# A change to a kernel

A Trainium2 kernel in Tile for eight cores. Each change is traced through the code before it is run; then its result is given, and at the end why.

## The inputs

From the reference program:

~~~python
kernel_name = 'mk_adj_resnorm_d2_adj_r2_dde396'
_drawn_inputs = setup_float32
def setup_float32(seed: int=0):
    np.random.seed(seed)
    _w = jnp.asarray
    def _rec_inputs():
        import jax
        import jax.numpy as jnp
        _gk = jax.random.key(0)
        x = -0.0005207 + 1.001 * jax.random.normal(jax.random.fold_in(_gk, 1), (8192, 128), jnp.float32)
        _a = jax.random.bernoulli(jax.random.fold_in(_gk, 2), 0.000488281, (8192, 8192))
        _a = jnp.logical_or(_a, jnp.eye(8192, dtype=bool))
        _af = _a.astype(jnp.float32)
        _af = _af * jax.random.uniform(jax.random.fold_in(_gk, 3), (8192, 8192), jnp.float32, 0.05, 1)
        adj = _af
        return (x, adj)
    x, adj = _rec_inputs()
    def _L0_gnn_setup():
        import jax, jax.numpy as jnp
        import numpy as np
        ALPHA = 0.1
        N, F = (8192, 128)
        key = jax.random.key(0)
        k1, k2, k3 = jax.random.split(key, 3)
        x = jax.random.normal(k1, (N, F), dtype=jnp.float32)
        adj = jax.random.uniform(k2, (N, N), dtype=jnp.float32)
        h = jax.random.normal(k3, (N, F), dtype=jnp.float32)
        return {'x': x, 'adj': adj, 'h': h}
    _L0_gnn_all = _L0_gnn_setup()
    _L0_gnn_in = {k: v for k, v in _L0_gnn_all.items() if k in ('h',)}
    del _L0_gnn_all
    def _L1_gnn_setup():
        import jax, jax.numpy as jnp
        import numpy as np
        N, IN_DIM, OUT_DIM = (4096, 128, 128)
        key = jax.random.key(0)
        k1, k2, k3, k4 = jax.random.split(key, 4)
        X = jax.random.normal(k1, (N, IN_DIM), dtype=jnp.float32)
        A = jax.random.uniform(k2, (N, N), dtype=jnp.float32)
        bound = 1.0 / np.sqrt(IN_DIM)
        W = jax.random.uniform(k3, (OUT_DIM, IN_DIM), minval=-bound, maxval=bound, dtype=jnp.float32)
        b = jax.random.uniform(k4, (OUT_DIM,), minval=-bound, maxval=bound, dtype=jnp.float32)
        return {'X': X, 'A': A, 'W': W, 'b': b}
    _L1_gnn_all = _L1_gnn_setup()
    _L1_gnn_in = {k: v for k, v in _L1_gnn_all.items() if k in ('W', 'b')}
    del _L1_gnn_all
    return {'x': x, 'adj': adj, 'L0_gnn_h': _L0_gnn_in['h'], 'L1_gnn_W': _L1_gnn_in['W'], 'L1_gnn_b': _L1_gnn_in['b']}
def setup_float32(seed=0):
    import zlib
    import numpy as np
    out = dict(_drawn_inputs(seed))
    spreads = {}
    factors = {}
    for name, (base, spread) in spreads.items():
        noise = np.random.default_rng([zlib.crc32(name.encode()), seed]).standard_normal(out[name].shape)
        drawn = base * np.exp(spread * noise) if base else spread * noise
        out[name] = jnp.asarray(drawn.astype(out[name].dtype))
    for name, factor in factors.items():
        out[name] = (out[name] * factor).astype(out[name].dtype)
    return out
def setup_inputs():
    return {k: jnp.asarray(v).astype(jnp.bfloat16) for k, v in setup_float32(0).items()}
~~~

## The kernel

This version passes the check below.

~~~python
import concourse.bass as bass
from concourse import mybir
from concourse.masks import make_identity
BF = mybir.dt.bfloat16
F32 = mybir.dt.float32
ACT = mybir.ActivationFunctionType
ALU = mybir.AluOpType
ENG = mybir.EngineType
NG = 8
XP = 130
def input_shard_spec():
    rows = (("core_a", "core_b", "hbm"), None)
    return {"adj": rows, "L0_gnn_h": rows}
def kernel(tc, ins, outs):
    nc = tc.nc
    x, adj, h = ins["x"], ins["adj"], ins["L0_gnn_h"]
    W, b = ins["L1_gnn_W"], ins["L1_gnn_b"]
    out = outs[0]
    pid = nc.sync.partition_id()
    groups = [list(range(8))]
    with (
        tc.sbuf_pool(name="big", bufs=1) as big,
        tc.sbuf_pool(name="stage", bufs=3) as stp,
        tc.sbuf_pool(name="small", bufs=2) as sm,
        tc.psum_pool(name="ps1", bufs=2) as ps1,
        tc.psum_pool(name="pst", bufs=1) as pst,
        tc.psum_pool(name="ps2", bufs=1) as ps2,
    ):
        adjT = [big.tile([128, 32, 32, 4, 2], BF, name=f"adjT{g}") for g in range(NG - 1)]
        xraw = big.tile([128, 64, 128], BF, name="xraw", tag="v")
        xa = big.tile([128, 64, XP], BF, name="xa", tag="u")
        res0 = big.tile([128, NG, 128], F32, name="res0")
        xo = big.tile([128, NG, 128], BF, name="xo")
        ho = big.tile([128, NG, 128], BF, name="ho")
        res = [big.tile([128, 128], F32, name=f"res{g}") for g in range(NG)]
        zsend = [big.tile([128, 128], BF, name=f"zs{g}") for g in range(NG)]
        zall = [big.tile([128, 8, 128], BF, name=f"zall{g}") for g in range(NG)]
        ofin = [big.tile([128, 2, 128], BF, name=f"ofin{k}") for k in range(NG // 2)]
        dinv = big.tile([128, NG], F32, name="dinv")
        ident = big.tile([128, 128], BF, name="ident")
        wT = big.tile([128, 128], BF, name="wT")
        bb = big.tile([128, 128], BF, name="bb")
        epsb = big.tile([128, 1], F32, name="epsb")
        oneb = big.tile([128, 1], F32, name="oneb")
        av = adj.rearrange("(q t g) (R h l) -> g h R q t l", t=4, q=32, g=8, R=8, h=2)
        xv = x.rearrange("(R h w e) f -> R w h (e f)", R=8, h=2, w=16)
        nc.vector.memset(xa[:, :, 128:129], 1.0)
        nc.vector.memset(epsb[:], 1e-5)
        nc.vector.memset(oneb[:], 1.0)
        warm = sm.tile([128, 1], F32, name="warm")
        nc.scalar.activation(warm[:], oneb[:], ACT.Sqrt, bias=epsb[:])
        make_identity(nc, ident[:])
        nc.gpsimd.dma_start(out=bb[:], in_=b[:].partition_broadcast(128))
        wsb = sm.tile([128, 128], BF, name="wsb")
        nc.gpsimd.dma_start(out=wsb[:], in_=W[:, :])
        pacc = [ps2.tile([128, 2, 128], F32, name=f"pacc{k}") for k in range(4)]
        def load(g, hh):
            st = stp.tile([128, 4, 2, 512], BF, name="st")
            for R in range(8):
                a, r = R // 2, R % 2
                nc.sync.dma_start(out=st[32 * a : 32 * a + 32, :, r], in_=av[g, hh, R])
            return st
        def flip(g, hh, st):
            w = st[:].rearrange("P t r l -> P (t r l)").bitcast(F32).rearrange("P (t p k) -> P t k p", t=4, k=16)
            d = adjT[g][:].rearrange("P k q t o -> P (k q t o)").bitcast(F32).rearrange("P (k q t) -> P t k q", t=4, q=32)
            for c in range(2):
                nc.vector.transpose(d[:, :, 16 * hh + 8 * c : 16 * hh + 8 * c + 8], w[:, :, 8 * c : 8 * c + 8])
        def blk(g, s):
            return adjT[g][:, s // 2, :, :, s % 2].rearrange("P q t -> P (q t)")
        def own_load(g0, g1):
            xr = x[bass.ds(pid * 1024, 1024), :].rearrange("(m g) f -> m g f", g=8)
            nc.sync.dma_start(out=xo[:, g0:g1], in_=xr[:, g0:g1])
            nc.sync.dma_start(out=ho[:, g0:g1], in_=h.rearrange("(m g) f -> m g f", g=8)[:, g0:g1])
        def own_res(g0, g1):
            nc.vector.scalar_tensor_tensor(
                res0[:, g0:g1], ho[:, g0:g1], 0.1, xo[:, g0:g1], op0=ALU.mult, op1=ALU.add)
        def pass1(g, between={}):
            p1 = ps1.tile([128, 132], F32, name="p1")
            for s in range(64):
                if s in between:
                    between[s]()
                nc.tensor.matmul(p1[:, 0:129], blk(g, s), xa[:, s, 0:129], start=(s == 0), stop=(s == 63))
            return p1
        def ln1(g, p1):
            t1 = sm.tile([128, 128], F32, name="t1")
            nc.vector.scalar_tensor_tensor(t1[:], p1[:, 0:128], 0.9, res0[:, g], op0=ALU.mult, op1=ALU.add)
            sd = sm.tile([128, 2], F32, name="sd")
            st6 = sm.tile([128, 6], F32, name="st6")
            mv = sm.tile([128, 2], F32, name="mv")
            nc.scalar.activation(sd[:, 1:2], p1[:, 128:129], ACT.Sqrt, bias=oneb[:])
            nc.vector.bn_stats(st6[:], t1[:])
            nc.vector.bn_aggr(mv[:], st6[:])
            nc.scalar.activation(sd[:, 0:1], mv[:, 1:2], ACT.Sqrt, bias=epsb[:])
            rs = sm.tile([128, 2], F32, name="rs")
            nc.vector.reciprocal(rs[:], sd[:])
            y = sm.tile([128, 128], F32, name="y")
            nc.vector.tensor_scalar(y[:], t1[:], mv[:, 0:1], rs[:, 0:1], op0=ALU.subtract, op1=ALU.mult)
            z = sm.tile([128, 128], BF, name="z")
            nc.scalar.activation(z[:], y[:], ACT.Copy, scale=rs[:, 1:2])
            nc.gpsimd.tensor_copy(dinv[:, g : g + 1], rs[:, 1:2])
            nc.gpsimd.tensor_tensor(res[g][:], y[:], bb[:], op=ALU.add)
            return z
        def ztrans(z):
            pT = pst.tile([128, 128], BF, name="pT")
            nc.tensor.transpose(pT[:], z[:], ident[:])
            zT = sm.tile([128, 128], BF, name="zT")
            nc.scalar.copy(zT[:], pT[:])
            return zT
        def zsend_all(g, zT):
            pz = pst.tile([128, 128], F32, name="pz")
            nc.tensor.matmul(pz[:], zT[:], wT[:], start=True, stop=True)
            nc.scalar.copy(zsend[g][:], pz[:])
            inc = 0
            for hh in range(2):
                inc += cx.remote_dma_broadcast_einops(
                    zall[g][:, 4 * hh : 4 * hh + 4], zsend[g][64 * hh : 64 * hh + 64], remote_sem=cx.sems[g],
                    repeat="R (w v) f -> S (R w) v f", sizes={"v": 4})
            cx.wait_inc(cx.sems[g], inc, acquire=[zall[g][:]])
        def keep_warm(n):
            for _ in range(n):
                nc.tensor.matmul(pacc[3][:, 0, :], ident[:], ident[:], start=True, stop=True)
        cnt = [0] * NG
        done = set()
        def emit(i, j):
            acc = pacc[i % 4][:, i // 4, :]
            done.add((i, j))
            cnt[i] += 1
            if cnt[i] == NG:
                nc.tensor.matmul(acc, ident[:], zsend[i][:], start=False, stop=False, skip_group_check=True)
            for u in range(8):
                nc.tensor.matmul(acc, blk(i, 32 * (u // 4) + 8 * (u % 4) + j), zall[j][:, u, :],
                                 start=(cnt[i] == 1 and i < 4 and u == 0), stop=(cnt[i] == NG and u == 7),
                                 skip_group_check=True)
        def fin(i):
            acc = pacc[i % 4][:, i // 4, :]
            t2 = sm.tile([128, 128], F32, name="t2")
            nc.vector.scalar_tensor_tensor(t2[:], acc, dinv[:, i : i + 1], res[i][:], op0=ALU.mult, op1=ALU.add)
            st6 = sm.tile([128, 6], F32, name="st6b")
            mv = sm.tile([128, 2], F32, name="mvb")
            nc.vector.bn_stats(st6[:], t2[:])
            nc.vector.bn_aggr(mv[:], st6[:])
            s2 = sm.tile([128, 1], F32, name="s2")
            nc.scalar.activation(s2[:], mv[:, 1:2], ACT.Sqrt, bias=epsb[:])
            r2 = sm.tile([128, 1], F32, name="r2")
            nc.vector.reciprocal(r2[:], s2[:])
            nc.vector.tensor_scalar(ofin[i // 2][:, i % 2], t2[:], mv[:, 0:1], r2[:], op0=ALU.subtract, op1=ALU.mult)
        def fill(g, n):
            if g < NG:
                cand = sorted(((i, j) for j in range(g) for i in range(g + 1) if (i, j) not in done), key=lambda c: (c[1] == g - 1, c))
            else:
                cand = [(i, j) for i in range(NG) for j in range(NG - 1) if (i, j) not in done]
            for i, j in cand[:n]:
                emit(i, j)
        with tc.manual_schedule(engines={ENG.PE, ENG.DVE, ENG.SP}):
            pw = pst.tile([128, 128], BF, name="pT")
            nc.tensor.transpose(pw[:], wsb[:], ident[:])
            nc.scalar.copy(wT[:], pw[:])
            with tc.collective(replica_groups=groups, shared_outs=[z[:] for z in zall], sems=NG) as cx:
                flip(0, 0, load(0, 0))
                for R in range(8):
                    nc.sync.dma_start(
                        out=xraw[16 * R : 16 * R + 16].rearrange("w (h e) f -> w h (e f)", h=2), in_=xv[R])
                for c in range(8):
                    if c in (1, 3, 4, 6, 7):
                        nc.vector.tensor_copy(xa[:, 8 * c : 8 * c + 8, 0:128], xraw[:, 8 * c : 8 * c + 8])
                    else:
                        nc.scalar.copy(xa[:, 8 * c : 8 * c + 8, 0:128], xraw[:, 8 * c : 8 * c + 8])
                flip(0, 1, load(0, 1))
                adjT.append(big.tile([128, 32, 32, 4, 2], BF, name="adjT7", tag="v"))
                own_load(0, 3)
                own_res(0, 3)
                between = {}
                for g in range(NG):
                    p1 = pass1(g, between)
                    hold = {}
                    if g < 3:
                        hold["z"] = ln1(g, p1)
                    if g + 1 < NG:
                        flip(g + 1, 0, load(g + 1, 0))
                    if g >= 3:
                        hold["z"] = ln1(g, p1)
                    if g + 1 < NG:
                        flip(g + 1, 1, load(g + 1, 1))
                    if g == 2:
                        own_load(3, NG)
                        own_res(3, NG)
                    fill(g, 5)
                    def tr(hold=hold):
                        hold["zT"] = ztrans(hold["z"])
                    def snd(g=g, hold=hold):
                        zsend_all(g, hold["zT"])
                    between = {}
                    if g < 2:
                        tr()
                        snd()
                    elif g + 1 < NG:
                        between = {4: tr, 14: snd}
                    if g == 0:
                        keep_warm(8)
                tr()
                fill(NG - 1, 1)
                snd()
            oall = big.tile([128, NG // 2, 8, 2, 128], BF, name="oall", tag="u")
            ov = out.rearrange("(R m k g) f -> k m R (g f)", R=8, k=4, g=2)
            with tc.collective(replica_groups=groups, shared_outs=[oall[:]], sems=NG // 2 + 1) as cx:
                fill(NG, 5)
                for i in range(NG):
                    for j in range(NG):
                        if (i, j) not in done:
                            emit(i, j)
                    fin(i)
                    e = i // 2
                    if i == NG - 2 or i == NG - 1:
                        o = i % 2
                        sem = cx.sems[e + o]
                        inc = cx.remote_dma_broadcast_einops(
                            oall[:, e, :, o], ofin[e][:, o], remote_sem=sem, repeat="R p f -> S p R f")
                        cx.wait_inc(sem, inc, acquire=[oall[:, e, :, o]])
                    elif i % 2 == 1:
                        inc = cx.remote_dma_broadcast_einops(
                            oall[:, e], ofin[e][:], remote_sem=cx.sems[e], repeat="R p g f -> S p R g f")
                        cx.wait_inc(cx.sems[e], inc, acquire=[oall[:, e]])
                    if i % 2 == 1:
                        nc.sync.dma_start(out=ov[e], in_=oall[:, e].rearrange("m R g f -> m R (g f)"))
~~~

## The check

Each version is built for the chip and then run in the instruction-level simulator with its race detector on. The run must end, and the outputs must be finite and agree with the reference within bounds. A version can fail by a data race, a semaphore race, a deadlock, NaN or inf, wrong values, a read of memory that it has not written, or a refusal by the build. The simulator fills memory that was never written with NaN and refuses most reads of bytes that still belong to an earlier tile. Tile gives a tile its slot at its first write; tiles of one tag take their slots in the order in which the code first writes them, while other ready work may be reordered; a deadlock over slots is found when the kernel is built.

## Change 1, to the kernel above

~~~diff
--- before.py
+++ after.py
@@ -29,14 +29,14 @@
         adjT = [big.tile([128, 32, 32, 4, 2], BF, name=f"adjT{g}") for g in range(NG - 1)]
         xraw = big.tile([128, 64, 128], BF, name="xraw", tag="v")
         xa = big.tile([128, 64, XP], BF, name="xa", tag="u")
-        res0 = big.tile([128, NG, 128], F32, name="res0")
+        resx = big.tile([128, NG, 128], F32, name="resx")
         xo = big.tile([128, NG, 128], BF, name="xo")
         ho = big.tile([128, NG, 128], BF, name="ho")
         res = [big.tile([128, 128], F32, name=f"res{g}") for g in range(NG)]
         zsend = [big.tile([128, 128], BF, name=f"zs{g}") for g in range(NG)]
         zall = [big.tile([128, 8, 128], BF, name=f"zall{g}") for g in range(NG)]
         ofin = [big.tile([128, 2, 128], BF, name=f"ofin{k}") for k in range(NG // 2)]
-        dinv = big.tile([128, NG], F32, name="dinv")
+        rsd = [big.tile([128, 2], F32, name=f"rsd{g}") for g in range(NG)]
         ident = big.tile([128, 128], BF, name="ident")
         wT = big.tile([128, 128], BF, name="wT")
         bb = big.tile([128, 128], BF, name="bb")
@@ -54,17 +54,23 @@
         wsb = sm.tile([128, 128], BF, name="wsb")
         nc.gpsimd.dma_start(out=wsb[:], in_=W[:, :])
         pacc = [ps2.tile([128, 2, 128], F32, name=f"pacc{k}") for k in range(4)]
-        def load(g, hh):
-            st = stp.tile([128, 4, 2, 512], BF, name="st")
+        stages = {}
+        def load(n):
+            if n >= 2 * NG:
+                return
+            g, hh = divmod(n, 2)
+            st = stages[n] = stp.tile([128, 4, 2, 512], BF, name="st")
             for R in range(8):
                 a, r = R // 2, R % 2
-                nc.sync.dma_start(out=st[32 * a : 32 * a + 32, :, r], in_=av[g, hh, R])
-            return st
-        def flip(g, hh, st):
-            w = st[:].rearrange("P t r l -> P (t r l)").bitcast(F32).rearrange("P (t p k) -> P t k p", t=4, k=16)
+                eng = nc.gpsimd if r else nc.sync
+                eng.dma_start(out=st[32 * a : 32 * a + 32, :, r], in_=av[g, hh, R])
+        def flip(n, parts=(0, 1)):
+            g, hh = divmod(n, 2)
+            w = stages[n][:].rearrange("P t r l -> P (t r l)").bitcast(F32).rearrange("P (t p k) -> P t k p", t=4, k=16)
             d = adjT[g][:].rearrange("P k q t o -> P (k q t o)").bitcast(F32).rearrange("P (k q t) -> P t k q", t=4, q=32)
-            for c in range(2):
-                nc.vector.transpose(d[:, :, 16 * hh + 8 * c : 16 * hh + 8 * c + 8], w[:, :, 8 * c : 8 * c + 8])
+            for c in parts:
+                k0 = 16 * hh + 8 * c
+                nc.vector.transpose(d[:, :, k0 : k0 + 8], w[:, :, 8 * c : 8 * c + 8])
         def blk(g, s):
             return adjT[g][:, s // 2, :, :, s % 2].rearrange("P q t -> P (q t)")
         def own_load(g0, g1):
@@ -73,7 +79,7 @@
             nc.sync.dma_start(out=ho[:, g0:g1], in_=h.rearrange("(m g) f -> m g f", g=8)[:, g0:g1])
         def own_res(g0, g1):
             nc.vector.scalar_tensor_tensor(
-                res0[:, g0:g1], ho[:, g0:g1], 0.1, xo[:, g0:g1], op0=ALU.mult, op1=ALU.add)
+                resx[:, g0:g1], ho[:, g0:g1], 0.1, xo[:, g0:g1], op0=ALU.mult, op1=ALU.add)
         def pass1(g, between={}):
             p1 = ps1.tile([128, 132], F32, name="p1")
             for s in range(64):
@@ -81,9 +87,9 @@
                     between[s]()
                 nc.tensor.matmul(p1[:, 0:129], blk(g, s), xa[:, s, 0:129], start=(s == 0), stop=(s == 63))
             return p1
-        def ln1(g, p1):
+        def ln1(g, p1, mid=None):
             t1 = sm.tile([128, 128], F32, name="t1")
-            nc.vector.scalar_tensor_tensor(t1[:], p1[:, 0:128], 0.9, res0[:, g], op0=ALU.mult, op1=ALU.add)
+            nc.vector.scalar_tensor_tensor(t1[:], p1[:, 0:128], 0.9, resx[:, g], op0=ALU.mult, op1=ALU.add)
             sd = sm.tile([128, 2], F32, name="sd")
             st6 = sm.tile([128, 6], F32, name="st6")
             mv = sm.tile([128, 2], F32, name="mv")
@@ -91,22 +97,22 @@
             nc.vector.bn_stats(st6[:], t1[:])
             nc.vector.bn_aggr(mv[:], st6[:])
             nc.scalar.activation(sd[:, 0:1], mv[:, 1:2], ACT.Sqrt, bias=epsb[:])
-            rs = sm.tile([128, 2], F32, name="rs")
+            if mid is not None:
+                mid()
+            rs = rsd[g]
             nc.vector.reciprocal(rs[:], sd[:])
             y = sm.tile([128, 128], F32, name="y")
             nc.vector.tensor_scalar(y[:], t1[:], mv[:, 0:1], rs[:, 0:1], op0=ALU.subtract, op1=ALU.mult)
             z = sm.tile([128, 128], BF, name="z")
             nc.scalar.activation(z[:], y[:], ACT.Copy, scale=rs[:, 1:2])
-            nc.gpsimd.tensor_copy(dinv[:, g : g + 1], rs[:, 1:2])
-            nc.gpsimd.tensor_tensor(res[g][:], y[:], bb[:], op=ALU.add)
-            return z
+            return z, y
         def ztrans(z):
             pT = pst.tile([128, 128], BF, name="pT")
             nc.tensor.transpose(pT[:], z[:], ident[:])
             zT = sm.tile([128, 128], BF, name="zT")
             nc.scalar.copy(zT[:], pT[:])
             return zT
-        def zsend_all(g, zT):
+        def zsend_all(g, zT, y):
             pz = pst.tile([128, 128], F32, name="pz")
             nc.tensor.matmul(pz[:], zT[:], wT[:], start=True, stop=True)
             nc.scalar.copy(zsend[g][:], pz[:])
@@ -116,6 +122,10 @@
                     zall[g][:, 4 * hh : 4 * hh + 4], zsend[g][64 * hh : 64 * hh + 64], remote_sem=cx.sems[g],
                     repeat="R (w v) f -> S (R w) v f", sizes={"v": 4})
             cx.wait_inc(cx.sems[g], inc, acquire=[zall[g][:]])
+            nc.gpsimd.tensor_tensor(res[g][:], y[:], bb[:], op=ALU.add)
+            own = sm.tile([128, 128], F32, name="own")
+            nc.gpsimd.tensor_scalar(own[:], zsend[g][:], rsd[g][:, 1:2], 0.0, op0=ALU.mult, op1=ALU.add)
+            nc.gpsimd.tensor_tensor(res[g][:], res[g][:], own[:], op=ALU.add)
         def keep_warm(n):
             for _ in range(n):
                 nc.tensor.matmul(pacc[3][:, 0, :], ident[:], ident[:], start=True, stop=True)
@@ -125,8 +135,6 @@
             acc = pacc[i % 4][:, i // 4, :]
             done.add((i, j))
             cnt[i] += 1
-            if cnt[i] == NG:
-                nc.tensor.matmul(acc, ident[:], zsend[i][:], start=False, stop=False, skip_group_check=True)
             for u in range(8):
                 nc.tensor.matmul(acc, blk(i, 32 * (u // 4) + 8 * (u % 4) + j), zall[j][:, u, :],
                                  start=(cnt[i] == 1 and i < 4 and u == 0), stop=(cnt[i] == NG and u == 7),
@@ -134,7 +142,7 @@
         def fin(i):
             acc = pacc[i % 4][:, i // 4, :]
             t2 = sm.tile([128, 128], F32, name="t2")
-            nc.vector.scalar_tensor_tensor(t2[:], acc, dinv[:, i : i + 1], res[i][:], op0=ALU.mult, op1=ALU.add)
+            nc.vector.scalar_tensor_tensor(t2[:], acc, rsd[i][:, 1:2], res[i][:], op0=ALU.mult, op1=ALU.add)
             st6 = sm.tile([128, 6], F32, name="st6b")
             mv = sm.tile([128, 2], F32, name="mvb")
             nc.vector.bn_stats(st6[:], t2[:])
@@ -151,52 +159,70 @@
                 cand = [(i, j) for i in range(NG) for j in range(NG - 1) if (i, j) not in done]
             for i, j in cand[:n]:
                 emit(i, j)
-        with tc.manual_schedule(engines={ENG.PE, ENG.DVE, ENG.SP}):
+        with tc.manual_schedule(engines={ENG.PE, ENG.DVE, ENG.SP, ENG.Pool}):
             pw = pst.tile([128, 128], BF, name="pT")
             nc.tensor.transpose(pw[:], wsb[:], ident[:])
             nc.scalar.copy(wT[:], pw[:])
             with tc.collective(replica_groups=groups, shared_outs=[z[:] for z in zall], sems=NG) as cx:
-                flip(0, 0, load(0, 0))
                 for R in range(8):
                     nc.sync.dma_start(
                         out=xraw[16 * R : 16 * R + 16].rearrange("w (h e) f -> w h (e f)", h=2), in_=xv[R])
+                load(0)
+                load(1)
+                own_load(0, 3)
+                load(2)
                 for c in range(8):
-                    if c in (1, 3, 4, 6, 7):
+                    if c in (1, 2, 4, 6, 7):
                         nc.vector.tensor_copy(xa[:, 8 * c : 8 * c + 8, 0:128], xraw[:, 8 * c : 8 * c + 8])
                     else:
                         nc.scalar.copy(xa[:, 8 * c : 8 * c + 8, 0:128], xraw[:, 8 * c : 8 * c + 8])
-                flip(0, 1, load(0, 1))
                 adjT.append(big.tile([128, 32, 32, 4, 2], BF, name="adjT7", tag="v"))
-                own_load(0, 3)
+                for n in range(2):
+                    flip(n)
+                    load(n + 3)
                 own_res(0, 3)
+                for c in (0, 1, 2, 3):
+                    for _ in range(8):
+                        nc.tensor.matmul(pacc[3][:, 0, :], ident[:], xa[:, 8 * c, 0:128], start=True, stop=True)
                 between = {}
                 for g in range(NG):
                     p1 = pass1(g, between)
+                    n = 2 * g + 2
                     hold = {}
+                    if g >= 3 and g + 1 < NG:
+                        flip(n)
+                        load(n + 3)
+                        if g == 3:
+                            own_res(3, NG)
+                    mid = (lambda: flip(n, (0,))) if g == 0 else None
+                    hold["z"], hold["y"] = ln1(g, p1, mid)
+                    def tr(hold=hold):
+                        hold["zT"] = ztrans(hold["z"])
+                    def snd(g=g, n=n, hold=hold):
+                        zsend_all(g, hold["zT"], hold["y"])
+                        if g >= 2:
+                            load(n + 4)
                     if g < 3:
-                        hold["z"] = ln1(g, p1)
+                        flip(n, (1,) if g == 0 else (0, 1))
+                        if g == 2:
+                            load(n + 3)
                     if g + 1 < NG:
-                        flip(g + 1, 0, load(g + 1, 0))
-                    if g >= 3:
-                        hold["z"] = ln1(g, p1)
-                    if g + 1 < NG:
-                        flip(g + 1, 1, load(g + 1, 1))
+                        flip(n + 1)
                     if g == 2:
                         own_load(3, NG)
-                        own_res(3, NG)
+                    if g == 0:
+                        keep_warm(22)
                     fill(g, 5)
-                    def tr(hold=hold):
-                        hold["zT"] = ztrans(hold["z"])
-                    def snd(g=g, hold=hold):
-                        zsend_all(g, hold["zT"])
+                    if g == 1:
+                        keep_warm(8)
                     between = {}
                     if g < 2:
                         tr()
                         snd()
+                        load(n + 3)
+                        load(n + 4)
                     elif g + 1 < NG:
-                        between = {4: tr, 14: snd}
-                    if g == 0:
-                        keep_warm(8)
+                        between = {4: tr, 14: snd} if g < 3 else {8: tr, 18: snd}
                 tr()
                 fill(NG - 1, 1)
                 snd()
~~~

### Trace

1. The hunks in order.
- `res0` becomes `resx`, same shape. `dinv` [128,8] becomes eight `rsd{g}` [128,2] F32 tiles.
- `load(n)`/`flip(n, parts)` are indexed by half-group, with tiles kept in `stages`. Odd R loads go out on gpsimd. Tag `st`, 3 slots.
- `ln1` gains `mid`, writes `rsd[g]`, returns `z, y`, and loses two Pool ops.
- `zsend_all` takes `y` and gains three Pool ops and tag `own`.
- `emit` loses the identity matmul. `fin` reads `rsd[i][:, 1:2]`.
- The main loop is reordered: Pool joins `manual_schedule`, warm-up matmuls read `xa` and write `pacc[3]`, and loads, flips and `own_res` move.

2. Names. `res0`, `dinv` and the `rs` tile have no reader left: `own_res` and `ln1` use `resx`, and `fin` uses `rsd`. `hold["y"]` is set by `hold["z"], hold["y"] = ln1(g, p1, mid)` before any `snd`. The `mid` lambda captures `n` late, but `ln1` calls it in the same trip, so n=2. `snd` binds `n=n`, so running it inside the next `pass1` keeps the old n.

3. Is every half loaded once and before its flip?
- Start: loads 0, 1, 2; flip 0, load 3; flip 1, load 4.
- g=0 (n=2): flip(2,(0,)) in `mid`, flip(2,(1,)), flip 3, then loads 5 and 6.
- g=1 (n=4): flips 4, 5; loads 7, 8.
- g=2 (n=6): flip 6, load 9, flip 7; load 10 comes in `snd` at s=14 of pass1(3).
- g=3 (n=8): flip 8, load 11, flip 9; load 12 in pass1(4).
- g=4: flip 10, load 13, flip 11; load 14 in pass1(5).
- g=5: flip 12, load 15, flip 13; load 16 returns at once.
- g=6: flips 14, 15; loads 17 and 18 return. At g=7, n=16, there is no flip and load 20 returns.

All sixteen halves are covered, and each flip's `stages[n]` exists.

4. Can the 3 stage slots deadlock? Load n needs flip n-3 complete. Load 3 follows flip 0, load 5 both parts of flip 2, load 6 flip 3, load 9 flip 6, load 10 flip 7, load 12 flip 9, load 15 flip 12. Each freeing flip is written earlier and needs an older load. First writes run in n order.

5. Can Pool's in-order queue close a cycle?
- Pool carries loads 0–4, then `snd(0)`'s three ops, then loads 5 and 6, and so on. Those ops need `zsend[0]`, `y` and `rsd[0]`, which come from ln1(0), `ztrans` and the `pz` matmul.
- Before them DVE holds only flips 0–3, and PE only pass1(0) and the keep-warm matmuls. None needs load 5.
- For the middle trip, load 10 follows `snd(2)`, whose z comes from ln1(2), written before flips 6 and 7. Flip 10 first appears at g=4.
- The engine of `cx.wait_inc` is not printed. If it is Pool, every core's send for g is written before its wait for g and needs no later group's data, so no ring forms.

6. `y` has 2 slots and now lives until the Pool add in `zsend_all`. ln1(g+2) reuses the slot of g. `snd(g)` is written during g or in pass1(g+1), so before ln1(g+2). `own` is written and read on Pool in order, one per group.

7. Algebra. The old form was (acc + zsend)·dinv + y + bb. The new one is acc·rsd + (y + bb + zsend·rsd). Column 1 of `rsd[g]` is the reciprocal of `sd[:, 1:2]`, the value `dinv` held. The values agree up to fp32 rounding.

8. The Pool operands are all SBUF: bf16 `zsend`, fp32 `y`, a [128,1] fp32 scalar, an immediate and bf16 `bb`. The Trainium skill bars GPSIMD from PSUM. The add that rereads `res[g]` and `own` depends on tracked tiles, so Tile inserts the waits, and each core touches its own partitions.

9. The gpsimd loads copy bf16 to bf16 as [32, 4, 512] with the leading dimension on partitions, so there is no cast or transpose. The two queues fill disjoint r halves. The flip depends on all eight DMAs.

10. PSUM bits. Does a `start=True` warm-up clear live sums in `pacc[3]`? The `xa` matmuls and `keep_warm(22)` precede any `emit`, since fill(0) is empty. fill(1) emits (0,0) and (1,0), in `pacc[0]` and `pacc[1]`, and `keep_warm(8)` follows. Row 3 first appears in fill(3) as (3,0), whose `start` clears the bank. Row 7 comes later, at fill(7), with no start, onto clear bits. The removed identity matmul ran at `cnt == NG`, so it never carried `start`, and `stop` still falls on u=7. Bank count is unchanged at 2+2+4=8.

11. Reads of moved data. The warm-up reads `xa[:, 8*c, 0:128]` for c=0..3, and all eight copies precede it. `own_res(3, NG)` runs at g=3 after `own_load(3, NG)` at g=2 and before ln1(3) reads `resx[:, 3]`. fill(3) reads up to zall[2], whose send is in pass1(3). adjT7's first write is flip 14, long after `xraw`'s copies.

12. Space in bytes per partition, with narrow tiles padded to 32.
- adjT 114688, v 16384, u 16640, resx 4096, xo and ho 4096, res 4096, zsend 2048, zall 16384, ofin 2048, rsd 256, ident/wT/bb 768, epsb/oneb 64: 181568.
- Stage 3×8192 = 24576: 206144.
- Small, per buffer: warm 32, wsb 256, t1 512, sd/st6/mv 96, y 512, z 256, zT 256, own 512, t2 512, st6b/mvb/s2/r2 128 = 3072. Twice is 6144: 212288.

The Trainium skill gives about 208 KiB usable. That leaves about 500 bytes; the earlier version left 1888. It fits on the printed tiles, though any unseen reservation between those figures would refuse it.

13. Weighing. No ordering or value fault was found. The riskiest new access is Pool's late read of `y` and `zsend[g]`, closed by the two `y` slots and by `snd(g)` preceding ln1(g+2). The residual risks are the margin of about 500 bytes and the unprinted engine of the collective's waits. A pass is expected; a refusal for space is the likeliest failure.

Verdict before the run: it passes the check (chance of passing: 81 in 100).

### Result

The version passed the check.

## Why change 1 passed

A near version deadlocked:

~~~text
concourse.bass_interp.DeadlockException: Deadlock detected!
Tile res0_126 (needed by I-407, InstTensorTensor from kernel.py::125) is waiting for a slot of tag 'res0' (without tag= or offset=, a tile's tag is its name) of pool 'big' (bufs=1); all of that tag's slots are held by res0_123.
Tile st_559 (needed by I-560, InstDMACopy from kernel.py::66) is waiting for a slot of tag 'st' (without tag= or offset=, a tile's tag is its name) of pool 'stage' (bufs=3); all of that tag's slots are held by st_411, st_420, st_550.
If the tiles on a line above must be live at the same time, raise bufs= for their tag or give some of them another tag.
[cut]
~~~

From that version to this one:

~~~diff
--- before.py
+++ after.py
@@ -30,5 +30,5 @@
         xraw = big.tile([128, 64, 128], BF, name="xraw", tag="v")
         xa = big.tile([128, 64, XP], BF, name="xa", tag="u")
-        res0 = big.tile([128, NG, 128], F32, name="res0")
+        resx = big.tile([128, NG, 128], F32, name="resx")
         xo = big.tile([128, NG, 128], BF, name="xo")
         ho = big.tile([128, NG, 128], BF, name="ho")
@@ -80,5 +80,5 @@
         def own_res(g0, g1):
             nc.vector.scalar_tensor_tensor(
-                res0[:, g0:g1], ho[:, g0:g1], 0.1, xo[:, g0:g1], op0=ALU.mult, op1=ALU.add)
+                resx[:, g0:g1], ho[:, g0:g1], 0.1, xo[:, g0:g1], op0=ALU.mult, op1=ALU.add)
         def pass1(g, between={}):
             p1 = ps1.tile([128, 132], F32, name="p1")
@@ -90,5 +90,5 @@
         def ln1(g, p1, mid=None):
             t1 = sm.tile([128, 128], F32, name="t1")
-            nc.vector.scalar_tensor_tensor(t1[:], p1[:, 0:128], 0.9, res0[:, g], op0=ALU.mult, op1=ALU.add)
+            nc.vector.scalar_tensor_tensor(t1[:], p1[:, 0:128], 0.9, resx[:, g], op0=ALU.mult, op1=ALU.add)
             sd = sm.tile([128, 2], F32, name="sd")
             st6 = sm.tile([128, 6], F32, name="st6")
~~~

Tile's message gives the rule: without `tag=` or `offset=`, a tile's tag is its name, and tag 'res0' of pool 'big' has one slot. `name=f"res{g}"` names its first tile `res0`. In the near version the wide tile was also `name="res0"`, so both needed that slot. The wide tile holds it until its last reader, `ln1` at g=7, while `res[0]` is first written by Pool in `zsend_all` at g=0. Here `name="resx"` gives the wide tile its own tag.

The second message line shows the rest of the ring, likely so. Pool is now in `manual_schedule`, so the halves of loads 5 and 6 sent on `nc.gpsimd` follow the blocked add (I-407). st_411, st_420 and st_550 fit loads 5, 6 and 7, with st_559 as load 8. Load 8 needs `flip(5)`, which needs Pool's half of load 5; `ln1(7)` lies behind those flips.

The kernel before change 1 has the same two names. There Pool is outside `manual_schedule` and every `st` load is on `nc.sync`, so this ring through Pool's queue cannot form. The blocked add there holds only one of the two slots of `y`. A `y` tile here waits for a slot only while both slots of its tag are held, and outside manual order Pool may run the adds of later groups first. Those adds most likely free the other slot each time, so `ln1` can reach g=7 and release the wide tile.

On a chip. No chip run of this version is shown, and a pass in the simulator leaves that open.

The trace in hindsight. The forecast was right, but the decisive point was missed: step 2 checked the readers of `resx`, never that the old name was also the tag of `res[0]`.

Step 5, "DVE holds only flips 0–3, and PE only pass1(0) and the keep-warm matmuls": DVE also has five `xa` copies, `own_res(0, 3)` and `ln1(0)`; PE also has the `wsb` transpose and the `xa` warm-ups.

Step 10, "at fill(7)": fill(7) emits (0,5) to (4,5); row 7 first appears in the closing loop.

Step 12, "the earlier version left 1888": there `res[0]` shares the wide tile's slot, so it left 512 bytes more.

The pass settles the margin of about 500 bytes. Step 5's open wait engine falls away: `wait_inc` executes nothing by default.

To carry over. When a change puts an engine under manual order, or moves loads onto the queue of such an engine, compare every tile name in a one-slot pool, f-string names expanded, since without `tag=` or `offset=` equal names share a slot, and under manual order the later tile's writer, while it waits for that slot, blocks everything queued behind it.
